# A change to a kernel

A Trainium2 kernel in raw Bass for eight cores. Each change is traced through the code before it is run; then its result is given, and at the end why.

## The inputs

From the reference program:

~~~python
kernel_name = 'mk_seq_postln_d1_jaxref_1024_d004fa'
def setup_inputs(seed: int = 0):
    np.random.seed(seed)
    _w = jnp.asarray
    def _L0_attn_setup():
        import jax, jax.numpy as jnp
        import numpy as np
        B, S, D, H, A = (2, 2048, 1024, 16, 64)
        INIT_STD = 0.02
        key = jax.random.key(seed)
        ks = jax.random.split(key, 5)
        return {'residual': jax.random.normal(ks[0], (B, S, D), dtype=jnp.float32), 'Wq': jax.random.normal(ks[1], (H, D, A), dtype=jnp.float32) * INIT_STD, 'Wk': jax.random.normal(ks[2], (H, D, A), dtype=jnp.float32) * INIT_STD, 'Wv': jax.random.normal(ks[3], (H, D, A), dtype=jnp.float32) * INIT_STD, 'Wo': jax.random.normal(ks[4], (H, A, D), dtype=jnp.float32) * INIT_STD, 'bq': jnp.zeros((H, A), dtype=jnp.float32), 'bk': jnp.zeros((H, A), dtype=jnp.float32), 'bv': jnp.zeros((H, A), dtype=jnp.float32), 'bo': jnp.zeros((D,), dtype=jnp.float32)}
    _L0_attn_in = _L0_attn_setup()
    def _L0_ffn_setup():
        import jax, jax.numpy as jnp
        import numpy as np
        B, S, H, F, E = (2, 2048, 1024, 4096, 8)
        key = jax.random.key(seed)
        ks = jax.random.split(key, 4)
        x = jax.random.normal(ks[0], (B, S, H), dtype=jnp.float32)
        w_router = jax.random.normal(ks[1], (H, E), dtype=jnp.float32) * 0.02
        w1 = jax.random.normal(ks[2], (E, H, F), dtype=jnp.float32) * 0.02
        b1 = jnp.zeros((E, F), dtype=jnp.float32)
        w2 = jax.random.normal(ks[3], (E, F, H), dtype=jnp.float32) * 0.02
        b2 = jnp.zeros((E, H), dtype=jnp.float32)
        return {'x': x, 'w_router': w_router, 'w1': w1, 'b1': b1, 'w2': w2, 'b2': b2}
    _L0_ffn_in = _L0_ffn_setup()
    _d = {
        "L0_attn_residual": _L0_attn_in["residual"],
        "L0_attn_Wq": _L0_attn_in["Wq"],
        "L0_attn_Wk": _L0_attn_in["Wk"],
        "L0_attn_Wv": _L0_attn_in["Wv"],
        "L0_attn_Wo": _L0_attn_in["Wo"],
        "L0_attn_bq": _L0_attn_in["bq"],
        "L0_attn_bk": _L0_attn_in["bk"],
        "L0_attn_bv": _L0_attn_in["bv"],
        "L0_attn_bo": _L0_attn_in["bo"],
        "L0_ffn_w_router": _L0_ffn_in["w_router"],
        "L0_ffn_w1": _L0_ffn_in["w1"],
        "L0_ffn_b1": _L0_ffn_in["b1"],
        "L0_ffn_w2": _L0_ffn_in["w2"],
        "L0_ffn_b2": _L0_ffn_in["b2"],
    }
    _x0 = _d["L0_attn_residual"]
    _d["L0_attn_residual"] = jax.random.normal(jax.random.fold_in(jax.random.key(seed), 1), (8, 2048, 1024), dtype=_x0.dtype)
    del _x0
    return _d
~~~

## The kernel

This version passes the check below. Parts that the changes do not touch are left out, as marked.

~~~python
import numpy as np
import itertools
from contextlib import ExitStack
import concourse.bass as bass
import concourse.mybir as mybir
from concourse.bass_utils import run_bass_kernel_spmd
F32 = mybir.dt.float32
BF16 = mybir.dt.bfloat16
I32 = mybir.dt.int32
U32 = mybir.dt.uint32
AF = mybir.ActivationFunctionType
ALU = mybir.AluOpType
AX = mybir.AxisListType
S, Dm, NH, HA, FF, EX = 2048, 1024, 16, 64, 4096, 8
KB = 1024
BIG = -1.0e9
RING, NB = 5, 16
NPASS = 23
DOWN = list(range(16, 23)) + list(range(16))
LAP = 9
GROUPS = [(g, c) for g in range(4) for c in range(8)]
STEPS = [(gi, d) for gi, (g, c) in enumerate(GROUPS) for d in range(2 * (g + 1))]
NX = len(STEPS)
FIRST = [STEPS.index((gi, 0)) for gi in range(32)]
LAST = [FIRST[gi] + 2 * (GROUPS[gi][0] + 1) - 1 for gi in range(32)]
PIECES = []
M_AT = [0] * 32
for _gi, (_g, _c) in enumerate(GROUPS):
    for _t in range(4):
        for _pc in range(_g + 1):
            PIECES.append(("S", _gi, _t, _pc))
            if _t == 0 and _pc == 0 and _gi > 0:
                M_AT[_gi - 1] = len(PIECES)
                PIECES.append(("M", _gi - 1, 0, 0))
M_AT[31] = len(PIECES)
PIECES.append(("M", 31, 0, 0))
NQ = len(PIECES)
def piece_times():
    due = [0] * NQ
    q = 0
    for gi in range(32):
        while q <= M_AT[gi]:
            due[q] = FIRST[gi] - 2
            q += 1
    at, used, x = [0] * NQ, {}, NX
    for q in range(NQ - 1, -1, -1):
        x = min(x, due[q])
        while x >= -1 and used.get(x, 0) >= (3 if x % 4 == 0 else 2):
            x -= 1
        used[x] = used.get(x, 0) + 1
        at[q] = max(x, -2)
    return at
PIECE_AT = piece_times()
EARLY = [q for q in range(NQ) if PIECE_AT[q] == -2]
BY_STEP = {x: [q for q in range(NQ) if PIECE_AT[q] == x] for x in range(-1, NX)}
EARLY_AFTER = [[q for i, q in enumerate(EARLY) if i * 24 // len(EARLY) == j] for j in range(24)]
NMR = 4
def first_key(x):
    return 2 * x
def build_nc():
    nc = bass.Bass("TRN2", target_bir_lowering=False)
    x_h = nc.dram_tensor("x", [S, Dm], F32, kind="ExternalInput")
    wq_h = nc.dram_tensor("wq", [NH, Dm, HA], F32, kind="ExternalInput")
    wk_h = nc.dram_tensor("wk", [NH, Dm, HA], F32, kind="ExternalInput")
    wv_h = nc.dram_tensor("wv", [NH, Dm, HA], F32, kind="ExternalInput")
    wo_h = nc.dram_tensor("wo", [NH, HA, Dm], F32, kind="ExternalInput")
    bq_h = nc.dram_tensor("bq", [NH, HA], F32, kind="ExternalInput")
    bk_h = nc.dram_tensor("bk", [NH, HA], F32, kind="ExternalInput")
    bv_h = nc.dram_tensor("bv", [NH, HA], F32, kind="ExternalInput")
    bo_h = nc.dram_tensor("bo", [1, Dm], F32, kind="ExternalInput")
    wr_h = nc.dram_tensor("wr", [Dm, EX], F32, kind="ExternalInput")
    w1_h = nc.dram_tensor("w1", [EX, Dm, FF], F32, kind="ExternalInput")
    b1_h = nc.dram_tensor("b1", [EX, FF], F32, kind="ExternalInput")
    w2_h = nc.dram_tensor("w2", [EX, FF, Dm], F32, kind="ExternalInput")
    b2_h = nc.dram_tensor("b2", [EX, Dm], F32, kind="ExternalInput")
    out_h = nc.dram_tensor("out", [S, Dm], F32, kind="ExternalOutput")
    x1_h = nc.dram_tensor("x1d", [S, Dm], F32, kind="Internal")
    x1b_h = nc.dram_tensor("x1bd", [S, Dm], BF16, kind="Internal")
    bhl_h = nc.dram_tensor("bhl", [40, FF + Dm], BF16, kind="Internal")
    ctx = ExitStack()
    AR_BYTES = 212800
    ar = ctx.enter_context(nc.sbuf_tensor("arena", [128, AR_BYTES], mybir.dt.uint8))
    ps = ctx.enter_context(nc.psum_tensor("ps", [128, 8, 512], F32))
    def V(off, dtype, *dims):
        n = int(np.prod(dims)) * mybir.dt.size(dtype)
        assert off % 32 == 0 and off + n <= AR_BYTES, (off, n)
        ap = ar[:, off:off + n].bitcast(dtype)
        if len(dims) > 1:
            names = " ".join(f"d{i}" for i in range(len(dims)))
            kw = {f"d{i}": dims[i] for i in range(len(dims) - 1)}
            ap = ap.rearrange(f"p ({names}) -> p {names}", **kw)
        return ap
    top = [0]
    def take(dtype, *dims):
        off = top[0]
        n = int(np.prod(dims)) * mybir.dt.size(dtype)
        top[0] = off + (n + 31) // 32 * 32
        return V(off, dtype, *dims)
    identb, epsb = take(BF16, 128), take(F32, 1)
    bnst, mv, rstd, nmb, lnv = (take(F32, 2, 12), take(F32, 2, 2), take(F32, 2), take(F32, 2),
                                take(F32, 2))
    idx_i, cnt_i = take(I32, 16), take(I32, 24)
    mA, mB, sel = take(F32, 16), take(F32, 8), take(BF16, 32)
    b1c, b2r = take(BF16, 2, 256), take(BF16, 1024)
    ACC = (top[0] + 63) // 64 * 64
    XTS = ACC + 64 * KB
    G = XTS + 32 * KB
    XBO = G + 80 * KB
    HTO = XBO + 14 * KB
    assert HTO + 13312 <= AR_BYTES, HTO + 13312
    R1, R2, R3, R4, R5, R6 = G + 48 * KB, XTS, ACC, ACC + 32 * KB, G, HTO
    top[0] = XBO
    identf, upper, iota128 = take(F32, 128), take(BF16, 128), take(F32, 128)
# ... lines 114 to 122 left out
    XGO = top[0]
# ... lines 124 to 127 left out
    QT, KT, ZT = V(R1, BF16, 8, 2048), V(R2, BF16, 8, 2048), V(R1, BF16, 8, 2048)
    Vt = V(R3, BF16, 16, 1024)
    XT = V(R4, BF16, 4, 8, 512)
    bst = V(R4 + 24 * KB, F32, 2, 128)
    Wq_in, Wk_in = V(R3, BF16, 16, 8, 64), V(R3 + 16 * KB, BF16, 16, 8, 64)
    Wq, Wk = V(R5, BF16, 8, 16, 64), V(R5 + 16 * KB, BF16, 8, 16, 64)
    Wv = V(R5 + 32 * KB, BF16, 16, 8, 64)
    xst, xb = V(R6, F32, 2, 1024), V(R6 + 8 * KB, BF16, 2, 1024)
    PT = V(R4, BF16, 4, 2, 512)
    lnb, zc = V(R4 + 8 * KB, F32, 2, 512), V(R4 + 12 * KB, F32, 2, 512)
    xr = V(R4 + 16 * KB, F32, 4, 1024)
    b_f, b_hl = V(G, F32, 5120), V(G + 20 * KB, BF16, 5120)
    Wo = V(G + 32 * KB, BF16, 8, 1024)
    x1T, x1b = V(R2, BF16, 2, 8, 128), V(R2 + 4 * KB, BF16, 3, 1024)
    bo_row = b2r
    oh_lo, rv, hi_eq = V(R4, F32, 16, 128), V(R4 + 8 * KB, F32, 16, 3, 16), V(R4 + 11 * KB, F32, 16, 16)
    top[0] = R4 + 12 * KB
    Lg, dl, ex, eqm, rkm, t1 = [take(F32, 16, 8) for _ in range(6)]
    lmax, idx8, ssum, wgt, rank, start, pos, lof, hif = [take(F32, 16) for _ in range(9)]
    Pi, loi, hii = [take(I32, 16) for _ in range(3)]
    assert top[0] <= R4 + 16 * KB
    nE, excl, incl = V(HTO, F32, 8), V(HTO + 32, F32, 8), V(HTO + 64, F32, 8)
    t64 = V(HTO + 128, F32, 8, 8)
    cmpA, cmpB, cmpM = V(HTO + 512, F32, 16, 8), V(HTO + 1024, F32, 8, 16), V(HTO + 1536, F32, 7, 16)
    eid, wg, eqA, wB = [V(HTO + 2048 + 64 * i, F32, 16) for i in range(4)]
    eP, te = V(HTO + 2304, F32, 24), V(HTO + 2400, F32, 8)
    acc = V(ACC, F32, 16, 1024)
    accf = V(ACC, F32, 16 * 1024)
    XTs, XTf, XB = V(XTS, BF16, 16, 8, 128), V(XTS, BF16, 16 * 1024), V(XBO, BF16, 7, 8, 128)
    arb = V(0, BF16, AR_BYTES // 2)
    W1g = [V(G + 16 * KB * i, BF16, 8, 4, 256) for i in range(RING)]
    W2g = [V(G + 16 * KB * i, BF16, 8, 1024) for i in range(RING)]
    HT, hs = V(HTO, BF16, NPASS, 2, 128), V(HTO + 46 * 256, BF16, 3, 256)
    xg = [V(XGO + i * 2 * KB, BF16, 1024) for i in range(4)]
    x_t = x_h.ap().rearrange("(n p) d -> n p d", p=128)
    x1_t = x1_h.ap().rearrange("(n p) d -> n p d", p=128)
    x1b_t = x1b_h.ap().rearrange("(n p) d -> n p d", p=128)
    w_qkv = [h.ap().rearrange("h (p j) a -> p h (j a)", p=128) for h in (wq_h, wk_h, wv_h)]
    wo_p = wo_h.ap().rearrange("h a d -> (h a) d").rearrange("(c p) d -> p c d", p=128)
    wr_p = wr_h.ap().rearrange("(c p) e -> p c e", p=128)
    bq_p = bq_h.ap().rearrange("(g y) a -> g (y a)", g=8)
    bk_p = bk_h.ap().rearrange("(g y) a -> g (y a)", g=8)
    bv_p = bv_h.ap().rearrange("h a -> (h a)").partition_broadcast(128)
    w1_p = w1_h.ap().rearrange("e (dc p) f -> dc p e f", p=128)
    w2_p = w2_h.ap().rearrange("e (fc p) d -> p e fc d", p=128)
    psb = [ps[:, b, :].bitcast(BF16) for b in range(8)]
    def piece(n):
        b, k = divmod(n, 4)
        if k < 2:
            return [(W1g[n % RING][:, :, i, :], w1_p[4 * k + i][:, :, b * 256:(b + 1) * 256])
                    for i in range(4)]
        return [(W2g[n % RING], w2_p[:, :, 2 * b + k - 2, :])]
    def loaded(n):
        return s_w[n % RING], 16 * sum(4 if m % 4 < 2 else 1 for m in range(n % RING, n + 1, RING))
    def sem(name):
        return nc.alloc_semaphore(name=name)
    s_k0, s_idb, s_kset, s_kst = sem("ident_set"), sem("identb"), sem("consts_set"), sem("consts")
    s_xin = [sem("x_in0"), sem("x_in1")]
    s_xcast, s_xtr, s_xev = sem("x_cast"), sem("x_tr"), sem("x_tr_ev")
    s_bin, s_btr, s_bev = sem("bias_in"), sem("bias_tr"), sem("bias_ev")
    s_wqin = [sem(f"wq_in{i}") for i in range(4)]
    s_wkin = [sem(f"wk_in{i}") for i in range(4)]
    s_wvin = sem("wv_in")
# ... lines 191 to 196 left out
    s_rx = [sem(f"rx_in{i}") for i in range(4)]
    s_omm, s_oadd, s_bn, s_agg = sem("o_mm"), sem("o_add"), sem("bn"), sem("bn_agg")
    s_lnv, s_rstd, s_nmb, s_x1, s_x1b = (sem("ln_var"), sem("rstd"), sem("shift"), sem("x1"),
                                         sem("x1_bf"))
    s_x1st = [sem(f"x1_st{i}") for i in range(4)]
    s_x1bst = [sem(f"x1b_st{i}") for i in range(3)]
    s_x1tr, s_x1tev, s_lmm = sem("x1_tr"), sem("x1_tr_ev"), sem("logit_mm")
    s_rt, s_rexp, s_rk, s_pm = sem("route"), sem("route_exp"), sem("rank_mm"), sem("perm_mm")
    s_idx, s_cnt = sem("slot_rows"), sem("pass_counts")
    s_w = [sem(f"w_in{i}") for i in range(RING)]
    s_bl, s_bk, s_bst, s_bdone = sem("b_in"), sem("b_split"), sem("b_st"), sem("b_clear")
    s_b1, s_b2 = [sem("b1_in0"), sem("b1_in1")], sem("b2_in")
    s_xg = [sem(f"xg_in{i}") for i in range(4)]
    s_acc = [sem(f"acc_in{i}") for i in range(4)]
    s_sel, s_rxt, s_rxev, s_xbc = sem("pass_tables"), sem("row_tr"), sem("row_tr_ev"), sem("xb_copy")
    s_u, s_hs, s_t, s_ht = sem("up_mm"), sem("up_ev"), sem("h_tr"), sem("h_tr_ev")
    s_d, s_add = sem("down_mm"), sem("down_add")
    s_ybn, s_yagg, s_ylnv, s_yrstd, s_ynmb, s_ynrm = (sem("y_bn"), sem("y_agg"), sem("y_lnv"),
                                                      sem("y_rstd"), sem("y_shift"), sem("y_norm"))
    s_out = sem("out_st")
    qkv_jobs = 24
    x_before = {0: 0, 6: 1, 12: 2, 18: 3}
    with nc.Block() as blk:
        @blk.gpsimd
        def _(g):
# ... lines 222 to 290 left out
            for p0 in (0, 32):
                g.dma_start(b_f[p0:p0 + 8, 0:FF], b1_h[:, :]).then_inc(s_bl, 16)
                g.dma_start(b_f[p0:p0 + 8, FF:FF + Dm], b2_h[:, :]).then_inc(s_bl, 16)
            g.wait_ge(s_bl, 64)
            g.tensor_copy(b_hl[0:64, :], b_f[0:64, :]).then_inc(s_bk, 1)
            g.wait_ge(s_bk, 1)
            g.tensor_sub(b_hl[32:64, :], b_f[32:64, :], b_hl[32:64, :]).then_inc(s_bk, 1)
            g.wait_ge(s_bk, 2)
            g.dma_start(bhl_h[:, :], b_hl[0:40, :]).then_inc(s_bst, 16)
            g.wait_ge(s_bst, 16)
            def weights(n):
                for dst, src in piece(n):
                    g.dma_start(dst, src).then_inc(s_w[n % RING], 16)
            weights(0)
            weights(1)
            g.wait_ge(s_omm, 16)
            for n in range(2, 5):
                weights(n)
            last_token = g.to_reg(S - 1)
            for i in range(3):
                g.wait_ge(s_x1bst[i], 16 * len(range(i, 16, 3)))
            g.wait_ge(s_idx, 1)
            for t in range(16):
                if t >= 4:
                    g.wait_ge(s_rxt, t - 3)
                g.indirect_dma_start(
                    xg[t % 4], None, x1b_h[:, :],
                    bass.IndirectOffsetOnAxis(ap=idx_i[:, t:t + 1].bitcast(U32), axis=0),
                    bounds_check=last_token, oob_is_err=False).then_inc(s_xg[t % 4], 16)
            for i in range(4):
                g.wait_ge(s_x1st[i], 64)
            g.wait_ge(s_sel, 1)
            for t in range(16):
                g.indirect_dma_start(
                    acc[:, t, :], None, x1_h[:, :],
                    bass.IndirectOffsetOnAxis(ap=idx_i[:, t:t + 1].bitcast(U32), axis=0),
                    bounds_check=last_token, oob_is_err=False).then_inc(s_acc[t // 4], 16)
            for n in range(5, 4 * NB):
                b, k = divmod(n - RING, 4)
                g.wait_ge(s_u if k < 2 else s_d, NPASS * (b + 1))
                weights(n)
            for t in range(16):
                g.wait_ge(s_ynrm, t + 1)
                g.indirect_dma_start(
                    out_h[:, :],
                    bass.IndirectOffsetOnAxis(ap=idx_i[:, t:t + 1].bitcast(U32), axis=0),
                    acc[:, t, :], None,
                    bounds_check=last_token, oob_is_err=False).then_inc(s_out, 16)
            g.wait_ge(s_out, 256)
        @blk.sync
        def _(s):
            s.dma_start(xst[:, 0, :], x_t[0]).then_inc(s_xin[0], 16)
            s.dma_start(xst[:, 1, :], x_t[1]).then_inc(s_xin[1], 16)
            s.dma_start(bst[0:8, 0, :], bq_p).then_inc(s_bin, 16)
            s.dma_start(bst[0:8, 1, :], bk_p).then_inc(s_bin, 16)
            for k in range(2, 16):
                s.wait_ge(s_xcast, k - 1)
                s.dma_start(xst[:, k % 2, :], x_t[k]).then_inc(s_xin[k % 2], 16)
            s.wait_ge(s_qk, 64)
            s.wait_ge(s_v, 32)
            for k in range(4):
                s.dma_start(xr[:, k, :], x_t[k]).then_inc(s_rx[k], 16)
            for k in range(16):
                s.wait_ge(s_x1, k + 1)
                s.dma_start(x1_t[k], xr[:, k % 4, :]).then_inc(s_x1st[k % 4], 16)
                s.wait_ge(s_x1b, k + 1)
                s.dma_start(x1b_t[k], x1b[:, k % 3, :]).then_inc(s_x1bst[k % 3], 16)
                if k >= 2 and k + 2 < 16:
                    s.wait_ge(s_x1st[(k - 2) % 4], 16 * ((k - 2) // 4 + 1))
                    s.dma_start(xr[:, (k + 2) % 4, :], x_t[k + 2]).then_inc(s_rx[(k + 2) % 4], 16)
            s.wait_ge(s_bst, 16)
            s.wait_ge(s_omm, 16)
            s.dma_start(b2r[0:40, :], bhl_h[:, FF:FF + Dm]).then_inc(s_b2, 16)
            for b in range(NB):
                if b >= 2:
                    s.wait_ge(s_u, NPASS * (b - 1))
                s.dma_start(b1c[0:40, b % 2, :], bhl_h[:, b * 256:(b + 1) * 256]
                            ).then_inc(s_b1[b % 2], 16)
        @blk.tensor
        def _(t):
            def x_transposes(k):
                t.wait_ge(s_xcast, k + 1)
                if k >= 2:
                    t.wait_ge(s_xev, k - 1)
                for j in range(8):
                    mm = t.transpose(psb[k % 2][:, j * 128:(j + 1) * 128],
                                     xb[:, k % 2, j * 128:(j + 1) * 128], identb[:, :])
                mm.then_inc(s_xtr, 1)
            def score_piece(q):
                kind, gi, tq, pc = PIECES[q]
                g, c = GROUPS[gi]
                t.wait_ge(s_s1free, q)
                if kind == "M":
                    if gi >= 8:
                        t.wait_ge(s_mfin, 4 * (gi - 8) + 4)
# ... lines 386 to 388 left out
                    mm.then_inc(s_s1, 1)
                    return
                lo = pc * 512
                hi = min(lo + 512, (4 * g + tq + 1) * 128)
# ... lines 393 to 399 left out
                if pc == g:
                    for m in range(2):
                        for hh in range(2):
                            p0 = 64 * hh
                            mm = t.matmul(ps[:, hh, w - 128 + 64 * m:w - 64 + 64 * m],
                                          maskQ[p0:p0 + 64, m, :], eye64[p0:p0 + 64, :],
                                          start=False, stop=(m == 1), tile_position=(p0, 0))
                mm.then_inc(s_s1, 1)
            def scores(x):
# ... lines 409 to 468 left out
            for tg in range(4):
                for j in range(qkv_jobs):
# ... lines 471 to 474 left out
                    if j < 16:
                        n, c = 16 * tg + j, j // 2
                        W = Wk if j % 2 else Wq
                        if tg == 0 and c % 2 == 0:
                            t.wait_ge(s_wkc if j % 2 else s_wqc, c // 2 + 1)
                        if n >= 4:
                            t.wait_ge(s_qkev, n - 3)
# ... lines 482 to 517 left out
            for k in range(19):
# ... lines 519 to 541 left out
                if k >= 3:
                    i = k - 3
                    t.wait_ge(s_x1tev, i + 1)
                    if i == 0:
                        t.wait_ge(s_zcp, 32)
                    for dc in range(8):
                        mm = t.matmul(ps[:, 6, i * 8:(i + 1) * 8], x1T[:, i % 2, dc, :],
                                      wr_bf[:, dc, :], start=(dc == 0), stop=(dc == 7))
                    mm.then_inc(s_lmm, 1)
            t.wait_ge(s_rt, 6)
            t.wait_ge(s_ln, 32)
            t.matmul(ps[:, 7, 0:136], upper[:, :], ohb[:, :, :].rearrange("p t e -> p (t e)"),
                     start=True, stop=False)
            for i in range(16):
                mm = t.matmul(ps[:, 7, (i + 1) * 8:136].rearrange("p (t e) -> p t e", e=8),
                              ones[:, :], ohb[:, i:i + 1, :].to_broadcast([128, 16 - i, 8]),
                              start=False, stop=(i == 15))
            mm.then_inc(s_rk, 1)
            t.wait_ge(s_rt, 27)
            for i in range(16):
                mm = t.matmul(ps[:, 5, 0:48], oh_lo[:, i, :],
                              rv[:, i, :, :].rearrange("p a b -> p (a b)"),
                              start=(i == 0), stop=(i == 15))
            mm.then_inc(s_pm, 1)
            t.wait_ge(s_cnt, 1)
            first = [t.alloc_register(name=f"expert{i}") for i in range(16)]
            for i in range(16):
                t.reg_load(first[i], cnt_i[0:1, i:i + 1])
            uses = itertools.count()
            def by_expert(out, lhsT, tile, offset, n, begin, end):
                with t.register(f"at{next(uses)}") as r:
                    t.reg_add(r, first[tile], G // 2 + offset)
                    v = bass.RuntimeValue.of_register_unchecked(r, min_val=0, max_val=G // 2 + 39 * KB)
                    cols = arb[:, bass.ds(v, n)]
                    twice = t.lower_val(cols.offset * 2)
                    place = bass.RegisterHandle(t.lower_ap(cols).regref, mybir.EngineType.PE)
                    mm = t.matmul(out, lhsT, cols, start=begin, stop=end)
                    t.free_register(twice)
                    t.free_register(place)
                return mm
            def rows_transposed(i):
                t.wait_ge(s_xg[i % 4], 16 * (i // 4 + 1))
                if i >= 2:
                    t.wait_ge(s_rxev, i - 1)
                for j in range(8):
                    mm = t.transpose(psb[6 + i % 2][:, j * 128:(j + 1) * 128],
                                     xg[i % 4][:, j * 128:(j + 1) * 128], identb[:, :])
                mm.then_inc(s_rxt, 1)
            def up(b, k):
                n = NPASS * b + k
                if k == 0:
                    for m in (4 * b, 4 * b + 1):
                        t.wait_ge(*loaded(m))
                    t.wait_ge(s_b1[b % 2], 16 * (b // 2 + 1))
                if n >= 2:
                    t.wait_ge(s_hs, n - 1)
                if b == 0 and k < 16:
                    t.wait_ge(s_rxev, k + 1)
                if b == 0 and k >= 16:
                    t.wait_ge(s_xbc, k - 15)
                for dc in range(8):
                    place = (4 * b + dc // 4) % RING
                    if k < 16:
                        by_expert(ps[:, n % 2, 0:256], XTs[:, k, dc, :], k,
                                  place * 8 * KB + (dc % 4) * 256, 256, dc == 0, False)
                    else:
                        t.matmul(ps[:, n % 2, 0:256], XB[:, k - 16, dc, :],
                                 W1g[place][:, k - 15, dc % 4, :], start=(dc == 0), stop=False)
                t.matmul(ps[:, n % 2, 0:256], sel[0:40, k:k + 1].to_broadcast([40, 128]),
                         b1c[0:40, b % 2, :], start=False, stop=True).then_inc(s_u, 1)
            def hidden_transposed(b, k):
                n = NPASS * b + k
                t.wait_ge(s_hs, n + 1)
                if n >= 2:
                    t.wait_ge(s_ht, n - 1)
                for i in range(2):
                    mm = t.transpose(psb[2 + n % 2][:, i * 128:(i + 1) * 128],
                                     hs[:, n % 3, i * 128:(i + 1) * 128], identb[:, :])
                mm.then_inc(s_t, 1)
            def down(b, j):
                k, m = DOWN[j], NPASS * b + j
                if j == 0:
                    for w in (4 * b + 2, 4 * b + 3):
                        t.wait_ge(*loaded(w))
                    if b == 0:
                        t.wait_ge(s_rxev, 16)
                        t.wait_ge(s_b2, 16)
                t.wait_ge(s_ht, NPASS * b + k + 1)
                if m >= 2:
                    t.wait_ge(s_add, m - 1)
                for i in range(2):
                    place = (4 * b + 2 + i) % RING
                    for half in range(2):
                        out = ps[:, 4 + 2 * (m % 2) + half, :]
                        end = b > 0 and i == 1
                        if k < 16:
                            mm = by_expert(out, HT[:, k, i, :], k, place * 8 * KB + half * 512, 512,
                                           i == 0, end)
                        else:
                            mm = t.matmul(out, HT[:, k, i, :],
                                          W2g[place][:, k - 15, half * 512:(half + 1) * 512],
                                          start=(i == 0), stop=end)
                if b == 0:
                    for half in range(2):
                        mm = t.matmul(ps[:, 4 + 2 * (m % 2) + half, :],
                                      sel[0:40, k:k + 1].to_broadcast([40, 128]),
                                      b2r[0:40, half * 512:(half + 1) * 512],
                                      start=False, stop=True)
                mm.then_inc(s_d, 1)
            t.wait_ge(s_pm, 1)
            t.wait_ge(s_sel, 1)
            rows_transposed(0)
            rows_transposed(1)
            for b in range(NB):
                for k in range(NPASS):
                    up(b, k)
                    if b == 0 and k + 2 < 16:
                        rows_transposed(k + 2)
                    if k > 0:
                        hidden_transposed(b, k - 1)
                    if b > 0 and k < LAP:
                        down(b - 1, NPASS - LAP + k)
                hidden_transposed(b, NPASS - 1)
                for j in range(NPASS - LAP if b < NB - 1 else NPASS):
                    down(b, j)
        @blk.vector
        def _(v):
            def x_cast(k):
                v.wait_ge(s_xin[k % 2], 16 * (k // 2 + 1))
                if k >= 2:
                    v.wait_ge(s_xtr, k - 1)
                v.tensor_copy(xb[:, k % 2, :].rearrange("p (j q) -> p j q", j=8),
                              xst[:, k % 2, :].rearrange("p (q j) -> p j q", j=8)
                              ).then_inc(s_xcast, 1)
            def piece_max(q):
                kind, gi, tq, pc = PIECES[q]
                g, c = GROUPS[gi]
                v.wait_ge(s_s1, q + 1)
                if kind == "M":
                    if gi >= NMR:
                        v.wait_ge(s_s2, 2 * (LAST[gi - NMR] + 1))
# ... lines 683 to 696 left out
            def z_copy(gi):
                v.wait_ge(s_av, 2 * (LAST[gi] + 1))
                if gi >= 2:
                    v.wait_ge(s_zt, gi - 1)
                v.tensor_copy(zc[:, gi % 2, :], ps[:, 6, :]).then_inc(s_zcp, 1)
            def z_out(gi):
                g, c = GROUPS[gi]
                v.wait_ge(s_zcp, gi + 1)
                v.wait_ge(s_rec, gi + 1)
                v.tensor_mul(ZT[:, c, g * 512:(g + 1) * 512], zc[:, gi % 2, :],
                             lnb[:, gi % 2, :]).then_inc(s_zt, 1)
# ... lines 708 to 738 left out
            for k in range(18):
# ... lines 740 to 745 left out
                if 1 <= k < 17:
                    i = k - 1
                    v.wait_ge(s_rstd, i + 1)
                    v.scalar_tensor_tensor(nmb[:, i % 2:i % 2 + 1], mv[:, i % 2, 0:1], -1.0,
                                           rstd[:, i % 2:i % 2 + 1], ALU.mult,
                                           ALU.mult).then_inc(s_nmb, 1)
                if k < 16:
                    v.wait_ge(s_oadd, k + 1)
                    for half in range(2):
                        v.bn_stats(bnst[:, k % 2, 6 * half:6 * half + 6],
                                   xr[:, k % 4, half * 512:(half + 1) * 512]).then_inc(s_bn, 1)
                    v.wait_ge(s_bn, 2 * k + 2)
                    if k >= 2:
# ... lines 759 to 776 left out
            v.wait_ge(s_rt, 3)
            v.scalar_tensor_tensor(eqm, dl, 0.0, e_bc, ALU.is_equal, ALU.mult).then_inc(s_rt, 1)
            v.wait_ge(s_rt, 4)
            v.tensor_reduce(idx8[:, :], eqm, AX.X, ALU.min).then_inc(s_rt, 1)
# ... lines 781 to 808 left out
            v.wait_ge(s_rt, 18)
            v.tensor_scalar(loi[:, :], Pi[:, :], 127, None, ALU.bitwise_and).then_inc(s_rt, 1)
            v.tensor_scalar(hii[:, :], Pi[:, :], 7, None, ALU.arith_shift_right).then_inc(s_rt, 1)
            v.wait_ge(s_rt, 20)
            v.tensor_copy(lof[:, :], loi[:, :]).then_inc(s_rt, 1)
# ... lines 814 to 826 left out
            v.scalar_tensor_tensor(rv[:, :, 2, :],
                                   idx8[:, :].unsqueeze(2).to_broadcast([128, 16, 16]), 8.0, hi_eq,
                                   ALU.add, ALU.mult).then_inc(s_rt, 1)
            v.tensor_tensor(cmpA, incl[:, :].unsqueeze(1).to_broadcast([128, 16, 8]),
                            t128[:, :].unsqueeze(2).to_broadcast([128, 16, 8]),
                            ALU.is_le).then_inc(s_rt, 1)
            v.tensor_tensor(cmpB, excl[:, :].unsqueeze(2).to_broadcast([128, 8, 16]),
                            t128[:, :].unsqueeze(1).to_broadcast([128, 8, 16]),
                            ALU.is_ge).then_inc(s_rt, 1)
            v.tensor_copy(eP[:, 16:23], e0[:, 1:8]).then_inc(s_rt, 1)
            v.wait_ge(s_rt, 29)
            v.reduce_sum(eP[:, 0:16], cmpA, AX.X).then_inc(s_rt, 1)
            v.reduce_sum(te[:, :], cmpB, AX.X).then_inc(s_rt, 1)
            v.wait_ge(s_pm, 1)
            v.tensor_copy(idx_i[:, :], ps[:, 5, 0:16]).then_inc(s_idx, 1)
            v.tensor_copy(wg[:, :], ps[:, 5, 16:32]).then_inc(s_rt, 1)
            v.tensor_copy(eid[:, :], ps[:, 5, 32:48]).then_inc(s_rt, 1)
            v.wait_ge(s_rt, 32)
            v.tensor_scalar(cnt_i[:, 0:16], eP[:, 0:16], 1024.0, None, ALU.mult).then_inc(s_rt, 1)
            v.tensor_scalar(cnt_i[:, 16:24], te[:, :], -1.0, 1024.0, ALU.add, ALU.mult
                            ).then_inc(s_rt, 1)
            v.wait_ge(s_rt, 36)
            v.tensor_scalar(sel[0:40, 0:23], eP[0:40, 0:23], rowid[0:40, 0:1], None,
                            ALU.is_equal).then_inc(s_cnt, 1)
            v.tensor_tensor(eqA[:, :], eid[:, :], eP[:, 0:16], ALU.is_equal).then_inc(s_rt, 1)
            v.tensor_tensor(cmpM, eid[:, :].unsqueeze(1).to_broadcast([128, 7, 16]),
                            e0[:, 1:8].unsqueeze(2).to_broadcast([128, 7, 16]),
                            ALU.is_equal).then_inc(s_rt, 1)
# ... lines 855 to 863 left out
            v.wait_ge(s_cnt, 1)
            begins = [v.alloc_register(name=f"tile{i}") for i in range(7)]
            for i in range(7):
                v.reg_load(begins[i], cnt_i[0:1, 17 + i:18 + i])
            at = [bass.RuntimeValue.of_register_unchecked(r, min_val=0, max_val=15 * KB)
                  for r in begins]
            for i in range(16):
                v.wait_ge(s_rxt, i + 1)
                v.tensor_copy(XTs[:, i, :, :], psb[6 + i % 2].rearrange("p (j q) -> p j q", j=8)
                              ).then_inc(s_rxev, 1)
            v.wait_ge(s_rxev, 16)
            for i in range(7):
                v.tensor_copy(XB[:, i, :, :].rearrange("p j q -> p (j q)"),
                              XTf[:, bass.ds(at[i], KB)]).then_inc(s_xbc, 1)
            def add(b, j):
                k, m = DOWN[j], NPASS * b + j
                v.wait_ge(s_d, m + 1)
                if j <= 7 and m > 0:
                    v.wait_ge(s_add, m)
                rows = acc[:, k, :] if k < 16 else accf[:, bass.ds(at[k - 16], KB)]
                weight = mA[:, k:k + 1] if k < 16 else mB[:, k - 16:k - 15]
                v.scalar_tensor_tensor(
                    rows, ps[:, 4 + 2 * (m % 2):6 + 2 * (m % 2), :].rearrange("p a b -> p (a b)"),
                    weight, rows, ALU.mult, ALU.add).then_inc(s_add, 1)
            def stats(i):
                v.wait_ge(s_add, NPASS * (NB - 1) + 8 + i)
                for half in range(2):
                    v.bn_stats(bnst[:, i % 2, 6 * half:6 * half + 6],
                               acc[:, i, half * 512:(half + 1) * 512]).then_inc(s_ybn, 1)
                v.wait_ge(s_ybn, 2 * i + 2)
                v.bn_aggr(mv[:, i % 2, :], bnst[:, i % 2, :]).then_inc(s_yagg, 1)
            def shift(i):
                v.wait_ge(s_yrstd, i + 1)
                if i >= 2:
                    v.wait_ge(s_ynrm, i - 1)
                v.scalar_tensor_tensor(nmb[:, i % 2:i % 2 + 1], mv[:, i % 2, 0:1], -1.0,
                                       rstd[:, i % 2:i % 2 + 1], ALU.mult,
                                       ALU.mult).then_inc(s_ynmb, 1)
            for i in range(4):
                v.wait_ge(s_acc[i], 64)
# ... lines 904 to 916 left out
        def _(s):
            def x_evac(k):
                s.wait_ge(s_xtr, k + 1)
                s.copy(XT[:, k // 4, :, (k % 4) * 128:(k % 4 + 1) * 128],
                       psb[k % 2].rearrange("p (j q) -> p j q", j=8)).then_inc(s_xev, 1)
            def exponents(x):
                gi, d = STEPS[x]
                g, c = GROUPS[gi]
                for i in range(2):
                    n = first_key(x) + i
                    q0 = max(2 * d + i - 4 * g, 0) * 128
                    s.wait_ge(s_s2, n + 1)
                    if n >= 4:
                        s.wait_ge(s_av, n - 3)
                    s.activation(PT[:, n % 4, :, q0:512], ps[:, 2 + 2 * i:4 + 2 * i, q0:512],
                                 AF.Exp).then_inc(s_exp, 1)
            def reciprocals(gi):
                s.wait_ge(s_av, 2 * (LAST[gi] + 1))
                if gi >= 2:
                    s.wait_ge(s_zt, gi - 1)
                s.activation(lnb[:, gi % 2, :], ps[:, 7, :], AF.Ln).then_inc(s_ln, 1)
                s.wait_ge(s_ln, gi + 1)
                s.activation(lnb[:, gi % 2, :], lnb[:, gi % 2, :], AF.Exp,
                             scale=-1.0).then_inc(s_rec, 1)
# ... lines 941 to 994 left out
            def hidden(b, k):
                n = NPASS * b + k
                s.wait_ge(s_u, n + 1)
                if n >= 3:
                    s.wait_ge(s_t, n - 2)
                s.activation(hs[:, n % 3, :], ps[:, n % 2, 0:256], AF.Relu).then_inc(s_hs, 1)
            def hidden_by_column(b, k):
                n = NPASS * b + k
                s.wait_ge(s_t, n + 1)
                s.copy(HT[:, k, :, :].rearrange("p i q -> p (i q)"), psb[2 + n % 2][:, 0:256]
                       ).then_inc(s_ht, 1)
# ... lines 1006 to 1011 left out
            def norm(i):
                s.wait_ge(s_ynmb, i + 1)
                s.activation(acc[:, i, :], acc[:, i, :], AF.Identity, bias=nmb[:, i % 2:i % 2 + 1],
                             scale=rstd[:, i % 2:i % 2 + 1]).then_inc(s_ynrm, 1)
# ... lines 1016 to 1029 left out
_NC_CACHE = None
def kernel(**inputs):
# ... lines 1032 to 1038 left out
    if _NC_CACHE is None:
        _NC_CACHE = build_nc()
# ... lines 1041 to 1056 left out
~~~

## The check

Each version is built for the chip and then run in the instruction-level simulator with its race detector on. The run must end, and the outputs must be finite and agree with the reference within bounds. A version can fail by a data race, a semaphore race, a deadlock, NaN or inf, wrong values, a read of memory that it has not written, or a refusal by the build. The simulator fills memory that was never written with NaN and refuses most reads of bytes that still belong to an earlier tile.

## Change 1, to the kernel above

~~~diff
--- before.py
+++ after.py
@@ -1,5 +1,4 @@
 import numpy as np
-import itertools
 from contextlib import ExitStack
 import concourse.bass as bass
 import concourse.mybir as mybir
@@ -77,6 +76,7 @@
     x1_h = nc.dram_tensor("x1d", [S, Dm], F32, kind="Internal")
     x1b_h = nc.dram_tensor("x1bd", [S, Dm], BF16, kind="Internal")
     bhl_h = nc.dram_tensor("bhl", [40, FF + Dm], BF16, kind="Internal")
+    w1b_h = nc.dram_tensor("w1b", [EX, Dm, FF], BF16, kind="Internal")
     ctx = ExitStack()
     AR_BYTES = 212800
     ar = ctx.enter_context(nc.sbuf_tensor("arena", [128, AR_BYTES], mybir.dt.uint8))
@@ -154,7 +154,6 @@
     acc = V(ACC, F32, 16, 1024)
     accf = V(ACC, F32, 16 * 1024)
     XTs, XTf, XB = V(XTS, BF16, 16, 8, 128), V(XTS, BF16, 16 * 1024), V(XBO, BF16, 7, 8, 128)
-    arb = V(0, BF16, AR_BYTES // 2)
     W1g = [V(G + 16 * KB * i, BF16, 8, 4, 256) for i in range(RING)]
     W2g = [V(G + 16 * KB * i, BF16, 8, 1024) for i in range(RING)]
     HT, hs = V(HTO, BF16, NPASS, 2, 128), V(HTO + 46 * 256, BF16, 3, 256)
@@ -168,7 +167,7 @@
     bq_p = bq_h.ap().rearrange("(g y) a -> g (y a)", g=8)
     bk_p = bk_h.ap().rearrange("(g y) a -> g (y a)", g=8)
     bv_p = bv_h.ap().rearrange("h a -> (h a)").partition_broadcast(128)
-    w1_p = w1_h.ap().rearrange("e (dc p) f -> dc p e f", p=128)
+    w1_p = w1b_h.ap().rearrange("e (dc p) f -> dc p e f", p=128)
     w2_p = w2_h.ap().rearrange("e (fc p) d -> p e fc d", p=128)
     psb = [ps[:, b, :].bitcast(BF16) for b in range(8)]
     def piece(n):
@@ -178,7 +177,10 @@
                     for i in range(4)]
         return [(W2g[n % RING], w2_p[:, :, 2 * b + k - 2, :])]
     def loaded(n):
-        return s_w[n % RING], 16 * sum(4 if m % 4 < 2 else 1 for m in range(n % RING, n + 1, RING))
+        before = range(n % RING, n + 1, RING)
+        if n % 4 < 2:
+            return s_w1[n % RING], 64 * sum(m % 4 < 2 for m in before)
+        return s_w2[n % RING], 16 * sum(m % 4 >= 2 for m in before)
     def sem(name):
         return nc.alloc_semaphore(name=name)
     s_k0, s_idb, s_kset, s_kst = sem("ident_set"), sem("identb"), sem("consts_set"), sem("consts")
@@ -203,7 +205,8 @@
     s_x1tr, s_x1tev, s_lmm = sem("x1_tr"), sem("x1_tr_ev"), sem("logit_mm")
     s_rt, s_rexp, s_rk, s_pm = sem("route"), sem("route_exp"), sem("rank_mm"), sem("perm_mm")
     s_idx, s_cnt = sem("slot_rows"), sem("pass_counts")
-    s_w = [sem(f"w_in{i}") for i in range(RING)]
+    s_w1, s_w2 = [sem(f"w1_in{i}") for i in range(RING)], [sem(f"w2_in{i}") for i in range(RING)]
+    s_wc = [sem(f"w1_cast{i}") for i in range(3)]
     s_bl, s_bk, s_bst, s_bdone = sem("b_in"), sem("b_split"), sem("b_st"), sem("b_clear")
     s_b1, s_b2 = [sem("b1_in0"), sem("b1_in1")], sem("b2_in")
     s_xg = [sem(f"xg_in{i}") for i in range(4)]
@@ -298,14 +301,18 @@
             g.wait_ge(s_bk, 2)
             g.dma_start(bhl_h[:, :], b_hl[0:40, :]).then_inc(s_bst, 16)
             g.wait_ge(s_bst, 16)
+            for n in range(32):
+                q, e = divmod(n, 8)
+                if n >= 3:
+                    g.wait_ge(s_wc[n % 3], 16 * (n // 3))
+                g.dma_start(w1b_h[e, :, q * 1024:(q + 1) * 1024],
+                            w1_h[e, :, q * 1024:(q + 1) * 1024]).then_inc(s_wc[n % 3], 16)
             def weights(n):
                 for dst, src in piece(n):
-                    g.dma_start(dst, src).then_inc(s_w[n % RING], 16)
-            weights(0)
-            weights(1)
+                    g.dma_start(dst, src).then_inc(s_w2[n % RING], 16)
             g.wait_ge(s_omm, 16)
-            for n in range(2, 5):
-                weights(n)
+            weights(2)
+            weights(3)
             last_token = g.to_reg(S - 1)
             for i in range(3):
                 g.wait_ge(s_x1bst[i], 16 * len(range(i, 16, 3)))
@@ -325,10 +332,11 @@
                     acc[:, t, :], None, x1_h[:, :],
                     bass.IndirectOffsetOnAxis(ap=idx_i[:, t:t + 1].bitcast(U32), axis=0),
                     bounds_check=last_token, oob_is_err=False).then_inc(s_acc[t // 4], 16)
-            for n in range(5, 4 * NB):
-                b, k = divmod(n - RING, 4)
-                g.wait_ge(s_u if k < 2 else s_d, NPASS * (b + 1))
-                weights(n)
+            for b in range(1, NB):
+                g.wait_ge(s_u, NPASS * b)
+                weights(4 * b + 2)
+                g.wait_ge(s_d, NPASS * b)
+                weights(4 * b + 3)
             for t in range(16):
                 g.wait_ge(s_ynrm, t + 1)
                 g.indirect_dma_start(
@@ -350,6 +358,13 @@
             s.wait_ge(s_v, 32)
             for k in range(4):
                 s.dma_start(xr[:, k, :], x_t[k]).then_inc(s_rx[k], 16)
+            s.wait_ge(s_bst, 16)
+            s.dma_start(b1c[0:40, 0, :], bhl_h[:, 0:256]).then_inc(s_b1[0], 16)
+            for i in range(3):
+                s.wait_ge(s_wc[i], 16 * len(range(i, 8, 3)))
+            for n in range(2):
+                for dst, src in piece(n):
+                    s.dma_start(dst, src).then_inc(s_w1[n], 16)
             for k in range(16):
                 s.wait_ge(s_x1, k + 1)
                 s.dma_start(x1_t[k], xr[:, k % 4, :]).then_inc(s_x1st[k % 4], 16)
@@ -358,14 +373,24 @@
                 if k >= 2 and k + 2 < 16:
                     s.wait_ge(s_x1st[(k - 2) % 4], 16 * ((k - 2) // 4 + 1))
                     s.dma_start(xr[:, (k + 2) % 4, :], x_t[k + 2]).then_inc(s_rx[(k + 2) % 4], 16)
-            s.wait_ge(s_bst, 16)
+            def weights(n):
+                for dst, src in piece(n):
+                    s.dma_start(dst, src).then_inc(s_w1[n % RING], 16)
             s.wait_ge(s_omm, 16)
             s.dma_start(b2r[0:40, :], bhl_h[:, FF:FF + Dm]).then_inc(s_b2, 16)
-            for b in range(NB):
+            for b in range(1, NB):
+                if b % 4 == 0:
+                    for i in range(3):
+                        s.wait_ge(s_wc[i], 16 * len(range(i, 2 * b + 8, 3)))
+                if b >= 2:
+                    s.wait_ge(s_d, NPASS * (b - 1))
+                weights(4 * b)
                 if b >= 2:
                     s.wait_ge(s_u, NPASS * (b - 1))
                 s.dma_start(b1c[0:40, b % 2, :], bhl_h[:, b * 256:(b + 1) * 256]
                             ).then_inc(s_b1[b % 2], 16)
+                s.wait_ge(s_u, NPASS * b)
+                weights(4 * b + 1)
         @blk.tensor
         def _(t):
             def x_transposes(k):
@@ -567,18 +592,16 @@
             first = [t.alloc_register(name=f"expert{i}") for i in range(16)]
             for i in range(16):
                 t.reg_load(first[i], cnt_i[0:1, i:i + 1])
-            uses = itertools.count()
-            def by_expert(out, lhsT, tile, offset, n, begin, end):
-                with t.register(f"at{next(uses)}") as r:
-                    t.reg_add(r, first[tile], G // 2 + offset)
-                    v = bass.RuntimeValue.of_register_unchecked(r, min_val=0, max_val=G // 2 + 39 * KB)
-                    cols = arb[:, bass.ds(v, n)]
-                    twice = t.lower_val(cols.offset * 2)
-                    place = bass.RegisterHandle(t.lower_ap(cols).regref, mybir.EngineType.PE)
-                    mm = t.matmul(out, lhsT, cols, start=begin, stop=end)
-                    t.free_register(twice)
-                    t.free_register(place)
+            def by_expert(out, lhsT, at, place, n, begin, end):
+                cols = ar[:, place:place + 14 * KB + 2 * n][:, bass.ds(at, 2 * n)].bitcast(BF16)
+                where = bass.RegisterHandle(t.lower_ap(cols).regref, mybir.EngineType.PE)
+                mm = t.matmul(out, lhsT, cols, start=begin, stop=end)
+                t.free_register(where)
                 return mm
+            def offset(r, k):
+                t.reg_mov(r, first[k])
+                return bass.RuntimeValue.of_register_unchecked(r, min_val=0, max_val=14 * KB,
+                                                               out_of_modulus=2 * KB)
             def rows_transposed(i):
                 t.wait_ge(s_xg[i % 4], 16 * (i // 4 + 1))
                 if i >= 2:
@@ -599,14 +622,16 @@
                     t.wait_ge(s_rxev, k + 1)
                 if b == 0 and k >= 16:
                     t.wait_ge(s_xbc, k - 15)
-                for dc in range(8):
-                    place = (4 * b + dc // 4) % RING
-                    if k < 16:
-                        by_expert(ps[:, n % 2, 0:256], XTs[:, k, dc, :], k,
-                                  place * 8 * KB + (dc % 4) * 256, 256, dc == 0, False)
-                    else:
-                        t.matmul(ps[:, n % 2, 0:256], XB[:, k - 16, dc, :],
-                                 W1g[place][:, k - 15, dc % 4, :], start=(dc == 0), stop=False)
+                with t.register(f"up{n}") as r:
+                    at = offset(r, k) if k < 16 else None
+                    for dc in range(8):
+                        place = (4 * b + dc // 4) % RING
+                        if k < 16:
+                            by_expert(ps[:, n % 2, 0:256], XTs[:, k, dc, :], at,
+                                      G + place * 16 * KB + (dc % 4) * 512, 256, dc == 0, False)
+                        else:
+                            t.matmul(ps[:, n % 2, 0:256], XB[:, k - 16, dc, :],
+                                     W1g[place][:, k - 15, dc % 4, :], start=(dc == 0), stop=False)
                 t.matmul(ps[:, n % 2, 0:256], sel[0:40, k:k + 1].to_broadcast([40, 128]),
                          b1c[0:40, b % 2, :], start=False, stop=True).then_inc(s_u, 1)
             def hidden_transposed(b, k):
@@ -629,18 +654,20 @@
                 t.wait_ge(s_ht, NPASS * b + k + 1)
                 if m >= 2:
                     t.wait_ge(s_add, m - 1)
-                for i in range(2):
-                    place = (4 * b + 2 + i) % RING
-                    for half in range(2):
-                        out = ps[:, 4 + 2 * (m % 2) + half, :]
-                        end = b > 0 and i == 1
-                        if k < 16:
-                            mm = by_expert(out, HT[:, k, i, :], k, place * 8 * KB + half * 512, 512,
-                                           i == 0, end)
-                        else:
-                            mm = t.matmul(out, HT[:, k, i, :],
-                                          W2g[place][:, k - 15, half * 512:(half + 1) * 512],
-                                          start=(i == 0), stop=end)
+                with t.register(f"down{m}") as r:
+                    at = offset(r, k) if k < 16 else None
+                    for i in range(2):
+                        place = (4 * b + 2 + i) % RING
+                        for half in range(2):
+                            out = ps[:, 4 + 2 * (m % 2) + half, :]
+                            end = b > 0 and i == 1
+                            if k < 16:
+                                mm = by_expert(out, HT[:, k, i, :], at,
+                                               G + place * 16 * KB + half * KB, 512, i == 0, end)
+                            else:
+                                mm = t.matmul(out, HT[:, k, i, :],
+                                              W2g[place][:, k - 15, half * 512:(half + 1) * 512],
+                                              start=(i == 0), stop=end)
                 if b == 0:
                     for half in range(2):
                         mm = t.matmul(ps[:, 4 + 2 * (m % 2) + half, :],
@@ -842,7 +869,7 @@
             v.tensor_copy(wg[:, :], ps[:, 5, 16:32]).then_inc(s_rt, 1)
             v.tensor_copy(eid[:, :], ps[:, 5, 32:48]).then_inc(s_rt, 1)
             v.wait_ge(s_rt, 32)
-            v.tensor_scalar(cnt_i[:, 0:16], eP[:, 0:16], 1024.0, None, ALU.mult).then_inc(s_rt, 1)
+            v.tensor_scalar(cnt_i[:, 0:16], eP[:, 0:16], 2048.0, None, ALU.mult).then_inc(s_rt, 1)
             v.tensor_scalar(cnt_i[:, 16:24], te[:, :], -1.0, 1024.0, ALU.add, ALU.mult
                             ).then_inc(s_rt, 1)
             v.wait_ge(s_rt, 36)
~~~

### Trace

1. Hunks in order.
 - `itertools` is dropped. `w1b_h`, a BF16 DRAM copy of w1, is added, and `w1_p` now views it. `arb` goes.
 - `loaded` splits `s_w` into `s_w1` and `s_w2`, five semaphores each. `s_wc` is three new semaphores.
 - gpsimd: 32 DRAM-to-DRAM casts; it then loads only W2 pieces, 4b+2 and 4b+3.
 - sync: b1c block 0 and pieces 0 and 1 move before the x1 loop; pieces 4b and 4b+1 go in the block loop.
 - tensor: `by_expert` indexes the byte arena with one register per pass.
 - vector: `cnt_i[:, 0:16]` is scaled by 2048.

2. Do the casts write all of w1b? `q, e = divmod(n, 8)`: n=0 gives q=0, e=0; n=13 gives q=1, e=5; n=31 gives q=3, e=7. Four quarters of 1024 columns times eight experts cover [8, 1024, 4096]. The cast is issued from gpsimd; the Trainium skill's DMA page ties casts to SWDGE, so it is legal there. The new sync loads go BF16 to BF16, so HWDGE is not asked to cast. Each cast has 1024 rows of 1024 elements, the same run count as an old W2 piece (128 x 8).

3. Can two casts in flight confuse `s_wc`? n=3 waits `s_wc[0]` >= 16, n=9 waits >= 48, n=31 waits `s_wc[1]` >= 160. Each semaphore therefore has one cast in flight. Sync first waits 16*len(range(i,8,3)): 48, 48, 32. Value 48 on `s_wc[0]` means n=0,3,6 landed, since n=9 is issued only after 48 is seen. At b=4 the bound is 16 casts: 96, 80, 80; at b=8, 24; at b=12, 32. Blocks 4 to 7 read columns 1024..2047, which is q=1, n=8..15. Later casts write other columns. No load precedes its cast, and no wait can be met by a mixture.

4. Is writing slots 0 and 1 early on sync ordered with the old contents? Slot 0 is G..G+16 KB, slot 1 up to G+32 KB. `b_f` and `b_hl` occupy G..G+30 KB. The last reader is `g.dma_start(bhl_h[:, :], b_hl[0:40, :])`, whose completion is `s_bst`; sync waits `s_bst` >= 16 first. The gpsimd copies are ordered before that by `s_bk`. Wq and Wk lie in the same 32 KB; sync has waited `s_qk` >= 64 above.
 The b1c write reads `bhl_h` after `s_bst`. b1c has its own `take`; only `b2r` is aliased to `bo_row`, and its load keeps `s_omm` >= 16.

5. Can the earlier `s_bst` and `s_wc` waits block sync for ever? The first four xr loads are issued above them. The x1 loop starts late, but gpsimd reaches `s_wc` from `s_bst` without any x1 event, and its next wait, `s_omm` 16, comes after all 32 casts. The part of gpsimd before the bias loads is left out, so its waits are not visible; the printed lines give no cycle.

6. Slot reuse, against the ring of five.
 - Piece 2 (slot 2, over Wo) and piece 3 (slot 3, over ZT) follow gpsimd's `s_omm` >= 16. Piece 4 (slot 4) follows sync's `s_omm` >= 16.
 - Piece 5, slot 0: sync waits `s_u` >= 23, so all up passes of block 0 have read piece 0. Piece 6, slot 1: gpsimd waits `s_u` >= 23. Piece 7, slot 2: `s_d` >= 23.
 - b=2: piece 8, slot 3 held piece 3: sync waits `s_d` >= 23. Piece 9, slot 4 held piece 4: `s_u` >= 46. Piece 10, slot 0 held piece 5: `s_u` >= 46. Piece 11, slot 1 held 6: `s_d` >= 46.
 - b=15: piece 60 waits `s_d` >= 322 (block 13, piece 55), 61 waits `s_u` >= 345 (piece 56 of block 14), 62 waits 345 on `s_u` (piece 57), 63 waits 345 on `s_d` (piece 58, block 14).
 Matmuls complete in program order by the TensorE page, so the increment on the last one covers the reads.

7. Do `loaded` counts match? Slot 0 holds 0 (W1), 5 (W1), 10 (W2), 15 (W2), 20 (W1). `loaded(5)` is `s_w1[0]` >= 128; `loaded(20)` is 192; `loaded(10)` is `s_w2[0]` >= 16, `loaded(15)` 32. A W1 piece makes four DMAs of 16, hence 64. Piece 5 is issued after `s_u` 23, by which time tensor waited 64, so no partial mixing. Sync now raises only `s_w1` and gpsimd only `s_w2`.

8. Is there a cycle in the block loops? up(1) needs 4, 5 and b1 block 1: sync issues 4 unblocked, then b1, then 5 after up(0). down(0) runs 14 trips after up(0), then 9 within up(1); `s_d` reaches 23 at up(1, 8). Piece 7 then loads, and down(1, 0) needs it only after up(1, 22). Piece 8 also waits only for `s_d` 23. For b=2 the sync order is `s_d` 23, `s_u` 23, `s_u` 46, all reached before up(2) needs them. b1c slot b%2 waits `s_u` 23(b-1), the end of up(b-2). The progression repeats to b=15; no cycle.

9. Do the new byte addresses hit the right columns? Expert stride in W1g is 4*256*2 = 2048 bytes, in W2g 1024*2 = 2048. eP up to 7 times 2048 gives 14336 = 14 KB, the stated maximum. Up: slot base + (dc%4)*512 + at, 512 bytes; the largest end is 1536+14336+512 = 16384, the slot's end. Down: half*1024+14336+1024 = 16384. Vector still reads `cnt_i` 17..23, whose scale stays 1024 as XTf elements; 0..15 is read by tensor alone. Scale and unit change together, so values hold.

10. Can a cached register value go stale? `offset` moves `first[k]` into a register named `up{n}` or `down{m}`, unique per call, and builds a fresh value. Within one call every (dc) or (i, half) has a different place, so a freed `where` is not wanted again under the same expression. Live at once are 16 experts, r and `where`. `out_of_modulus=2*KB` states the alignment that the dynamic bitcast to BF16 needs. How the builder lowers that bitcast is not printed; nothing visible refuses it. Register and alignment closed as far as shown.

11. Remaining names: `s_w`, `arb` and `uses` have no printed reader left. Eight more semaphores are allocated. SBUF does not grow.

12. No fault was reached. The riskiest new access is sync's load of W1 from `w1b_h`, closed by the `s_wc` waits at 48, 48, 32 and again at every b%4==0; the slot writes are closed by `s_bst` and the `s_u`/`s_d` bounds. What doubt remains is the dynamic bitcast in `by_expert`. The forecast is a pass.

Verdict before the run: it passes the check (chance of passing: 80 in 100).

### Result

The version passed the check. It also gave the right result on a Trainium2 chip.

## Why change 1 passed

A near version failed with a semaphore race:

~~~text
SemaphoreRace: Pool (I-151) waits for semaphore $175 w1_cast0 >= 16, which can be met by Pool (I-148) (incremented it to 16) and also by Pool (I-150) (incremented it to 48): on hardware the wait may pass after either.
~~~

From that version to this one (the hunks that bear on the fault; one other is left out):

~~~diff
--- before.py
+++ after.py
@@ -203,6 +206,6 @@
     s_rt, s_rexp, s_rk, s_pm = sem("route"), sem("route_exp"), sem("rank_mm"), sem("perm_mm")
     s_idx, s_cnt = sem("slot_rows"), sem("pass_counts")
-    s_w = [sem(f"w_in{i}") for i in range(RING)]
-    s_wc = [sem(f"w1_cast{q}") for q in range(4)]
+    s_w1, s_w2 = [sem(f"w1_in{i}") for i in range(RING)], [sem(f"w2_in{i}") for i in range(RING)]
+    s_wc = [sem(f"w1_cast{i}") for i in range(3)]
     s_bl, s_bk, s_bst, s_bdone = sem("b_in"), sem("b_split"), sem("b_st"), sem("b_clear")
     s_b1, s_b2 = [sem("b1_in0"), sem("b1_in1")], sem("b2_in")
@@ -302,10 +305,10 @@
                 q, e = divmod(n, 8)
                 if n >= 3:
-                    g.wait_ge(s_wc[(n - 3) // 8], 16 * ((n - 3) % 8 + 1))
+                    g.wait_ge(s_wc[n % 3], 16 * (n // 3))
                 g.dma_start(w1b_h[e, :, q * 1024:(q + 1) * 1024],
-                            w1_h[e, :, q * 1024:(q + 1) * 1024]).then_inc(s_wc[q], 16)
+                            w1_h[e, :, q * 1024:(q + 1) * 1024]).then_inc(s_wc[n % 3], 16)
             def weights(n):
                 for dst, src in piece(n):
-                    g.dma_start(dst, src).then_inc(s_w[n % RING], 16)
+                    g.dma_start(dst, src).then_inc(s_w2[n % RING], 16)
             g.wait_ge(s_omm, 16)
             weights(2)
@@ -358,8 +361,9 @@
             s.wait_ge(s_bst, 16)
             s.dma_start(b1c[0:40, 0, :], bhl_h[:, 0:256]).then_inc(s_b1[0], 16)
-            s.wait_ge(s_wc[0], 128)
+            for i in range(3):
+                s.wait_ge(s_wc[i], 16 * len(range(i, 8, 3)))
             for n in range(2):
                 for dst, src in piece(n):
-                    s.dma_start(dst, src).then_inc(s_w[n], 16)
+                    s.dma_start(dst, src).then_inc(s_w1[n], 16)
             for k in range(16):
                 s.wait_ge(s_x1, k + 1)
@@ -372,10 +376,11 @@
             def weights(n):
                 for dst, src in piece(n):
-                    s.dma_start(dst, src).then_inc(s_w[n % RING], 16)
+                    s.dma_start(dst, src).then_inc(s_w1[n % RING], 16)
             s.wait_ge(s_omm, 16)
             s.dma_start(b2r[0:40, :], bhl_h[:, FF:FF + Dm]).then_inc(s_b2, 16)
             for b in range(1, NB):
                 if b % 4 == 0:
-                    s.wait_ge(s_wc[b // 4], 128)
+                    for i in range(3):
+                        s.wait_ge(s_wc[i], 16 * len(range(i, 2 * b + 8, 3)))
                 if b >= 2:
                     s.wait_ge(s_d, NPASS * (b - 1))
~~~

The place most easily broken is the throttle on the 32 casts that fill `w1b_h`. With up to three casts in flight, a wait naming an intermediate value must know which casts raised it.

The near version put a quarter's eight casts on one `s_wc[q]`. Casts 0, 1 and 2 are issued with no wait, and cast 3 waits `s_wc[0]` >= 16. The message says that wait can be met by I-148 (to 16) and also by I-150 (to 48); likely these are casts 0 and 2. The Trainium skill's DMA page gives the rule: two DMAs in flight on one semaphore fill each other's counts.

Here `g.wait_ge(s_wc[n % 3], 16 * (n // 3))` precedes each cast from the fourth (n >= 3) on, and that cast increments the same `s_wc[n % 3]`; casts 0, 1 and 2 each go first on a semaphore of their own. Cast 3 waits 16, which only cast 0 can have made. Cast 6 waits 32, reachable only once cast 3 has landed. Sync's 48, 48 and 32 are then full counts of casts 0 to 7, since cast 9, the next on `s_wc[0]`, is issued only after 48.

The near version's `s_wc[0]` >= 128 was already the full count of eight, and its casts write disjoint regions. Wrong data from the early pass there does not follow from the printed lines, and was not run on a chip.

The trace in hindsight. The forecast was right. Step 3 decided it: "Each semaphore therefore has one cast in flight" is what keeps this version clear of the race that the near version failed with. Steps 6 and 7 add the slot reuse and the split of the weight counts. Recounted, the 96, 80, 80 at b=4, the 322 and 345 at b=15, the slot ends of 16384 and the eight added semaphores all hold. Step 5 rested on left-out gpsimd lines, and step 10 left open how the builder lowers the dynamic bitcast in `by_expert`. The result settles both: the build accepted it, the run ended, and the chip's output was right.

To carry over. When several DMAs are kept in flight under a throttle, check that each increment that an intermediate wait does not count is ordered after that wait or after the increments it counts: one way is to give each in-flight position its own semaphore, as the Trainium skill's DMA page asks, and recount the consumers' totals for that layout.
